# A change to a kernel

A Trainium2 kernel in raw Bass. Each change is traced through the code before it is run; then its result is given, and at the end why.

## The inputs

From the reference program:

~~~python
kernel_name = 'mk_decoder_postln_d1_seqx_r4_7f9eba'
~~~

The reference program's inputs, by name, type and shape:

~~~text
x: float32 [32, 112, 256]
ctx_1024: float32 [32, 375, 256]
mask_BxSxS2_ff0: float32 [32, 112, 375]
L0_attn_norm1_w: float32 [256]
L0_attn_in_proj_w: float32 [1064, 256]
L0_attn_conv_w: float32 [544, 1, 4]
L0_attn_conv_b: float32 [544]
L0_attn_A_param: float32 [8, 16]
L0_attn_dt_bias: float32 [8]
L0_attn_D_skip: float32 [8]
L0_attn_out_proj_w: float32 [256, 512]
L0_attn_out_proj_b: float32 [256]
L0_attn_norm2_w: float32 [256]
L0_attn_fc1_w: float32 [1024, 256]
L0_attn_fc1_b: float32 [1024]
L0_attn_fc2_w: float32 [256, 1024]
L0_attn_fc2_b: float32 [256]
L0_xattn_ln_g: float32 [256]
L0_xattn_ln_b: float32 [256]
L0_xattn_cln_g: float32 [256]
L0_xattn_cln_b: float32 [256]
L0_xattn_Wq: float32 [256, 1024]
L0_xattn_Wkv: float32 [256, 128]
L0_xattn_Wout: float32 [1024, 256]
L0_xattn_W1: float32 [256, 2048]
L0_xattn_W2: float32 [1024, 256]
L0_ffn_w1: float32 [1024, 256]
L0_ffn_b1: float32 [1024]
L0_ffn_w2: float32 [256, 1024]
L0_ffn_b2: float32 [256]
~~~

## The kernel

This version passes the check below. Parts that the changes do not touch are left out, as marked.

~~~python
from contextlib import ExitStack
import numpy as np
import concourse.bass as bass
from concourse import mybir
FP32 = mybir.dt.float32
INT32 = mybir.dt.int32
FP16 = mybir.dt.float16
FP8 = mybir.dt.float8e4
ALU = mybir.AluOpType
ACT = mybir.ActivationFunctionType
B, S, D = 32, 112, 256
J = 375
GB = 4
NG = B // GB
# ... lines 15 to 26 left out
HA, DH = 16, 64
KA = HA * DH // 128
# ... lines 29 to 32 left out
LOG1P = [float(c) for c in np.polynomial.chebyshev.Chebyshev.interpolate(
    lambda w: np.log1p(w) / w, 10, domain=[1e-9, 1]).convert(kind=np.polynomial.Polynomial).coef]
class Count:
    def __init__(self, sem, per, first=0, apart=None):
        self.sem, self.per, self.first, self.apart = sem, per, first, apart
    def value(self, i, k):
        return i * self.per + (k + self.first)
def hold(eng, count, i, k=0, apart=None):
    v = count.value(i, k)
    if isinstance(v, int) and v <= 0:
        return
    eng.wait_ge(count.sem, v)
    if apart is not None:
        eng.sem_inc(apart, 1)
# ... lines 47 to 71 left out
def mixer(nc, ctx0, PS, ident, i_in, x_dram, xm_dram, bc_roots, w):
    sb = Arena(nc, SCAN_AT)
# ... lines 74 to 103 left out
    sb = Arena(nc, MIXED_AT)
# ... lines 105 to 122 left out
    def count(name, per):
        return Count(ctx0.enter_context(nc.semaphore(name)), per)
# ... lines 125 to 130 left out
    ew = PS[:, 7, 0:T]
# ... lines 132 to 185 left out
    def bank(n):
        return PS[:, n, :]
# ... lines 188 to 195 left out
    def sync(sp, early_loads):
        def tokens_in(i):
            sp.dma_start(X[:, i % XR, :, :], x_dram[i * GB:(i + 1) * GB, :, :].rearrange("b s d -> s b d")).then_inc(x_in[i % XR].sem, 16)
        def tokens_out(i):
            sp.wait_ge(b_out.sem, b_out.value(i, GB))
            sp.dma_start(xm_dram[i * GB:(i + 1) * GB, :, :].rearrange("b s d -> s b d"), x1[:, i % XR, :, :]).then_inc(x_out[i % XR].sem, 16)
# ... lines 202 to 208 left out
        sp.dma_start(ident[:, :], w["ident"]).then_inc(i_in, 16)
# ... lines 210 to 235 left out
    def tensor(pe, column_means):
        def turn_tokens(i):
# ... lines 238 to 243 left out
            for k in range(KD):
                for b in range(GB):
                    last = pe.transpose(bank(tokens_at(i) + k)[:, b * S:(b + 1) * S], xs[:, b, k * 128:(k + 1) * 128], ident[0:S, 0:S])
            last.then_inc(a_xt.sem, 1)
        def in_tile(n, to):
            for k in range(KD):
                last = pe.matmul(to, w_in[:, k, n * 128:(n + 1) * 128], xa[:, k, :], start=(k == 0), stop=(k == KD - 1))
# ... lines 251 to 280 left out
        def turn_u(i):
            pe.wait_ge(a_si.sem, a_si.value(i, a_si.per))
            for b in range(GB):
                if b == 3:
                    pe.wait_ge(a_uTc.sem, a_uTc.value(i, 1))
                for k in range(KI):
                    last = pe.transpose(bank(b % 3)[0:S, k * 128:(k + 1) * 128], ua[:, k, b * S:(b + 1) * S], ident[:, :])
                last.then_inc(a_uT.sem, 1)
        def scan(i):
# ... lines 290 to 302 left out
            for b in range(GB):
# ... lines 304 to 307 left out
                for j in range(NQ):
                    rows, at = (j + 1) * Q, slice(j * HG * Q, (j + 1) * HG * Q)
                    for c in range(2):
                        for g in range(2):
                            part = slice(64 * g, 64 * g + 64)
                            last = pe.matmul(bank(2 * (b % 2) + g)[0:rows, at], Rb[part, c, b, j * S:j * S + rows], Lm[part, c, b * NQ + j, :, :],
# ... lines 314 to 332 left out
        def turn_mixed(i):
            pe.wait_ge(b_nv.sem, b_nv.value(i, b_nv.per))
            for k in range(KD):
                for b in range(GB):
                    last = pe.transpose(bank(turned_at(i) + k)[:, b * S:(b + 1) * S], xs[:, b, k * 128:(k + 1) * 128], ident[0:S, 0:S])
# ... lines 338 to 416 left out
    def scalar(act):
# ... lines 418 to 487 left out
        def heads(i, part):
            if part == 0:
                act.wait_ge(a_L.sem, a_L.value(i, 2))
                hold(act, b_mt, i - 1, b_mt.per)
            for n in range(2 * part, 2 * part + 2):
# ... lines 493 to 565 left out
    def vector(dve, mean_weights, centred):
        def roots(i):
# ... lines 568 to 716 left out
        def tiles(i):
# ... lines 718 to 724 left out
            roots(i)
# ... lines 726 to 735 left out
        dve.memset(PS[:, 0:4, :], 0.0).then_inc(s_psum.sem, 1)
# ... lines 737 to 867 left out
        pool.wait_ge(s_acol.sem, 2)
        chain(0)
        right(0)
        for i in range(NG):
            if i + 1 < NG:
                chain(i + 1)
                right(i + 1)
            if i + 1 == NG:
                pool.wait_ge(s_w2.sem, 5 * 16)
            residuals_b(i)
    return sync, tensor, scalar, vector, gpsimd
ROWS = 128
NP = HA // 2 * S // ROWS
STEPS = GB * NP
U = 2 * STEPS
NV = 4
NB = 2
SLOT = 4
MISC = (6, 7, 5)
SEATS = len(MISC)
XB = 2
RESULT, TOKENS, TOKENS_FIRST, FINAL = (12, 13, 16), (20, 23, 24), (16, 17, 20), {STEPS - 2: (0,), STEPS - 1: (1, 2)}
BLK = 32
RB = ROWS // BLK
# ... lines 892 to 900 stand in the diff
TH = GH * S
HLN = 3 * GH + 1 + RSQRT
def schedule():
    at = {(p, s): [] for p in range(STEPS) for s in "XY"}
    for n, p in enumerate(OUT_AT):
        at[p, "Y"].append(("out", n // 4, n % 4))
    for n, s in enumerate("XY"):
        at[11, s].append(("back", n))
        at[17, s].append(("ftoken", n))
        at[25 + n, "Y"].append(("down", n))
        at[26, s].append(("token", n))
    for f in range(KH):
        at[GATE_AT[f], "X"].append(("gate", f))
        at[VALUE_AT[f], "Y"].append(("value", f))
    for n in range(KH):
        at[UP_AT[n], "Y"].append(("up", n))
    for b in range(GB):
        at[(b - 1) % GB * NP + NP - 2, "X"].insert(0, ("kv", b))
    at[STEPS - 1, "Y"] += [("query", n) for n in range(QUERIES)]
    for n in range(QUERIES, KA):
        at[n - QUERIES, "X"].append(("query", n))
    return at
def schedule_first(at):
    first = {place: [piece for piece in at[place] if piece[0] not in ("gate", "value")] for place in at}
    tiles = [(kind, f) for f in range(KH) for kind in ("gate", "value")]
    for n, piece in enumerate(tiles):
# ... lines 927 to 940 left out
BEHIND = ([("out", c, n) for c in range(KD) for n in range(4)] + [("back", 0), ("back", 1), ("ftoken", 0), ("ftoken", 1)]
# ... lines 942 to 950 left out
class Seats:
    def __init__(self):
        body, opening = ([x for p in range(STEPS) for s in "XY" for x in at[p, s] if x[0] != "out" or x[2] == 3] for at in (AT, AT_FIRST))
        self.start, _ = self.places(STARTED)
        self.first, n0 = self.places([("start",) + x for x in STARTED] + [x for x in opening if x not in BEHIND])
        self.body, self.per = self.places(body)
        self.last, _ = self.places([x for x in body if x not in AHEAD])
# ... lines 958 to 964 left out
        return at, n
    def before(self, it, piece):
        k = seat(piece)
        if it < 0:
            return k, self.start[piece]
        if it == 0:
            return k, self.first[piece]
        if it == NG - 1:
            return k, self.base[k] + (NG - 1) * self.per[k] + self.last[piece]
        return k, it * self.per[k] + (self.base[k] + self.body[piece])
def norm_stats(dve, i, src, bn, mv, done, width, k0=0, ready=lambda b: None):
    for b in range(width):
        ready(b)
        dve.bn_stats(bn[:, b, :], src(b)).then_inc(done.sem, 1)
    for b in range(width):
        dve.wait_ge(done.sem, done.value(i, k0 + b + 1))
        dve.bn_aggr(mv[:, b, :], bn[:, b, :]).then_inc(done.sem, 1)
def norm_root(dve, i, mv, st, done, width, k0=0):
    v, y, t = st[:, 0:width], st[:, width:2 * width], st[:, 2 * width:3 * width]
    dve.wait_ge(done.sem, done.value(i, k0 + 2 * width))
    dve.tensor_scalar(v, mv[:, 0:width, 1], LN_EPS, None, ALU.add).then_inc(done.sem, 1)
    dve.wait_ge(done.sem, done.value(i, k0 + 2 * width + 1))
    rsqrt(dve, v, y, t, done, i, k0 + 2 * width + 1)
def norm_apply(dve, src, dst, mv, st, done, width):
# ... lines 989 to 995 stand in the diff
    fb1 = sb("f_b1", [128, KH])
    st = sb("x_st", [128, 64])
    bn = sb("x_bn", [128, 4 * GB, 6])
    mv = sb("x_mv", [128, 4 * GB, 2])
    kvb = sb("x_kvb", [128, 1])
    cgm = sb("x_cgm", [128, KD])
    wkv = sb("x_wkv", [128, KD, 2 * DH])
    X = sb("X", [S, XB, GB, D])
    wq = sb("x_wq", [128, KD, HA * DH])
    fb2 = sb("f_b2", [S, D])
    fw2q = sb("f_w2q", [128, KH, D], FP8)
    fb2q = sb("f_b2q", [S, D], FP16)
    xs = sb("x_xs", [S, GB, D])
    xn = sb("x_xn", [128, KD, T])
    qT = sb("x_qT", [128, GB, KA * S])
    ff = sb("x_ff", [128, KH, T])
    cT = sb("x_cT", [128, KD, J])
    rb = sb("x_rb", [128, J])
    kT = sb("x_kT", [128, 2, J])
    vT = sb("x_vT", [128, JW])
    va = sb("x_va", [128, 2, JC, DH])
    mk = sb("x_mk", [ROWS, SLOT, J])
    pr = sb("x_pr", [ROWS, 2 * SLOT, JW])
# ... lines 1019 to 1026 stand in the diff
    hq = sb("f_hq", [128, KH, T], FP8)
    oT = sb("x_oT", [128, KD, T])
    fxn = sb("f_xn", [128, KD, T])
    so = sb("x_so", [S, GB, D])
    OT.append(sb("x_OT1", [128, GB, KA * S]))
    wo = sb("x_wo", [128, KA, D])
    w2 = sb("x_w2", [128, KH, D])
    fw1 = sb("f_w1", [128, KD, HID])
    assert sb.at <= ARENA_END
    def count(name, per, first=0):
        return Count(ctx0.enter_context(nc.semaphore(name)), per, first, apart)
    ln_g, ln_b, cg, cb = (cols[:, 2 * n:2 * n + 2] for n in range(4))
    fw2 = ff[:, :, 0:D]
    oq = th[0:S, :, :].rearrange("p k t -> p (k t)").bitcast(FP16)[:, 0:GB * D].rearrange("p (b d) -> p b d", d=D)
    l_q = count("x_lq", 0)
    l_kv = count("x_lkv", 0)
    l_x = [count(f"x_lx{n}", 16) for n in range(XB)]
    l_w1 = count("x_lw1", 0)
    l_w2 = count("x_lw2", 0)
    l_up = count("f_lup", 0)
    l_down = count("f_ldown", 0)
    s_half = count("x_half", 0)
    s_q = count("f_q", 0)
    l_cx = count("x_lcx", 16 * GB)
# ... lines 1051 to 1057 stand in the diff
    w_mean = count("w_mean", 0)
    w_done = count("w_done", 0)
    l_mk = [count(f"x_lmk{n}", 16 * STEPS // SLOT) for n in range(SLOT)]
    full = [count(f"x_full{n}", 0) for n in range(SEATS)]
    free = [count(f"x_free{n}", 0) for n in range(SEATS)]
    seats = Seats()
    x_ln = count("x_ln", LN)
    x_th = count("x_th", KH)
    c_ln = count("c_ln", GB * CLN)
    c_v = count("c_v", GB)
    h_s = count("h_s", U)
    h_m = count("h_m", U)
    h_e = count("h_e", U)
    h_r = count("h_r", STEPS)
    h_n = count("h_n", U)
    h_t = count("h_t", U)
    h_o = count("h_o", NB * GB)
    o_c = count("o_c", 2 * GB)
    o_s = count("o_s", 2)
    o_ff = count("o_ff", 1)
    o_ln = count("o_ln", LN)
    f_s = count("f_s", 2, 1)
    f_ln = count("f_ln", LN)
    f_out = count("f_out", 16, 1)
# ... lines 1082 to 1087 left out
    t_fx = count("t_fx", 1)
    t_up = count("t_up", KH)
    t_hq = count("t_hq", KH)
    t_dn = count("t_dn", 1)
    t_s = count("t_s", 1)
    t_fl = count("t_fl", HLN)
    t_out = count("t_out", 16)
    def bank(n):
        return PS[:, n, :]
    def token(ap, i, b):
        return ap[:, i % XB, b, :]
    def vacant(eng, it, piece):
        k, n = seats.before(it, piece)
        if n > 0:
            eng.wait_ge(free[k].sem, n)
        return bank(MISC[k]), full[k].sem
    def filled(eng, it, piece):
        k, n = seats.before(it, piece)
        eng.wait_ge(full[k].sem, n + 1)
        return bank(MISC[k]), free[k].sem
    def emptied(eng, it, piece):
        k, n = seats.before(it, piece)
        eng.wait_ge(free[k].sem, n + 1)
    def back(i, p, n):
# ... lines 1112 to 1119 stand in the diff
        return slice(GH * h, GH * h + GH)
    def end_bank(h, c):
        if h == 0:
            return bank(5)[:, c * TH:(c + 1) * TH]
        return bank((5, 7)[c])[:, 0:TH]
    def held_by(it, b):
        return it + 1 if b == 0 else it
    def made_in(i, b):
        return i - 1 if b == 0 else i
    def early_loads(sp):
        sp.dma_start(cols[:, :], w["x_cols"]).then_inc(l_kv.sem, 16)
        sp.dma_start(wkv[:, :, :], w["x_wkv"]).then_inc(l_kv.sem, 16)
    def column_means(pe):
        pe.wait_ge(w_col.sem, 1)
        for k in range(KD):
            pe.matmul(bank(4)[:, 0:2 * DH], cgm[:, k:k + 1].to_broadcast([128, 128]), wkv[:, k, :], start=(k == 0), stop=(k == KD - 1))
        for k in range(KD):
            last = pe.matmul(bank(4)[:, 2 * DH:2 * DH + 1], wkv[:, k, :], cb[:, k:k + 1], start=(k == 0), stop=(k == KD - 1))
        last.then_inc(w_mean.sem, 1)
    def mean_weights(dve):
        dve.wait_ge(l_kv.sem, 2 * 16)
        dve.tensor_scalar(cgm[:, :], cg, 1.0 / D, None, ALU.mult).then_inc(w_col.sem, 1)
    def centred(dve):
        dve.wait_ge(w_mean.sem, 1)
        for k in range(KD):
            dve.scalar_tensor_tensor(out=wkv[:, k, :], in0=wkv[:, k, :], scalar=cg[:, k:k + 1], in1=bank(4)[:, 0:2 * DH],
                                     op0=ALU.mult, op1=ALU.subtract).then_inc(w_done.sem, 1)
        dve.tensor_copy(kvb[:, :], bank(4)[:, 2 * DH:2 * DH + 1]).then_inc(w_done.sem, 1)
    def sync(sp, mlp):
        def masks(i, p):
            b, r = divmod(p, NP)
            hold(sp, h_m, i, 2 * (p - SLOT) + 2)
            src = mask_dram[i * GB + b, Q * r:Q * r + ROWS, :]
            sp.dma_start(mk[:, p % SLOT, :], src).then_inc(l_mk[p % SLOT].sem, 16)
        def contexts(i, b):
# ... lines 1155 to 1178 stand in the diff
        def roots_in(i, b):
            sp.wait_ge(l_rs.sem, l_rs.value(i, 16 * (b + 1)))
            sp.dma_start(rb[:, :], roots_dram[:, :].rearrange("p t -> (p t)").unsqueeze(0).to_broadcast([128, J])).then_inc(l_rb.sem, 16)
        def tokens_in(i):
            sp.dma_start(X[:, i % XB, :, :], xm_dram[i * GB:(i + 1) * GB, :, :].rearrange("b s d -> s b d")).then_inc(l_x[i % XB].sem, 16)
        def group(it, first=False, last=False):
            for p in range(STEPS):
                if p == 13 and not first and not last:
                    sp.wait_ge(o_s.sem, o_s.value(it, 0))
                    tokens_in(it + 1)
                if p + 3 < STEPS:
# ... lines 1190 to 1197 stand in the diff
                    tokens_out(LAST)
                if first and p == MLP_NORM + 4:
                    for i in range(NG - XR, NG):
                        stored(i)
                    for dst, src in ((w2[:, :, :], w["x_w2"]), (wo[:, :, :], w["x_wo"])):
                        sp.dma_start(dst, src).then_inc(l_w2.sem, 16)
# ... lines 1204 to 1209 stand in the diff
                if r == 1:
                    filled(sp, made_in(it, b), ("kv", b))
                    turned_in(g, n)
                if r == 2:
                    roots_out(g, n)
                    if g + (n + 1) // GB < NG:
                        contexts(g + (n + 1) // GB, (n + 1) % GB)
# ... lines 1217 to 1223 stand in the diff
            sp.wait_ge(f_ln.sem, f_ln.value(i, LN))
            sp.dma_start(out_dram[i * GB:(i + 1) * GB, :, :].rearrange("b s d -> s b d"), so[:, :, :]).then_inc(f_out.sem, 16)
        tokens_out, stored, scanned, mixed = mlp
        stored(0)
        tokens_in(0)
        contexts(0, 0)
        scanned()
        sp.dma_start(wq[:, :, :], w["x_wq"]).then_inc(l_q.sem, 16)
        turned_in(0, 0)
        for p in range(3):
            masks(0, p)
        for dst, src in ((fw2[:, :, :], w["f_w2"]), (fb2[:, :], w["f_b2"])):
            sp.dma_start(dst, src).then_inc(l_down.sem, 16)
        stored(1)
        tokens_in(1)
        mixed()
        sp.dma_start(w1[:, :, :], w["x_w1"]).then_inc(l_w1.sem, 16)
        roots_out(0, 0)
# ... lines 1242 to 1253 stand in the diff
            sp.dma_start(out_dram[b0:b0 + GH, :, :].rearrange("b s d -> s b d"), xs[:, pair_of(h), :]).then_inc(t_out.sem, 16)
        sp.wait_ge(f_out.sem, f_out.value(NG - 1, 0))
        sp.wait_ge(t_out.sem, t_out.value(2, 0))
    def gpsimd(pool):
        pool.wait_ge(l_w2.sem, 2 * 16)
        pool.tensor_scalar(w2[:, :, :], w2[:, :, :], 0.5, None, ALU.mult).then_inc(s_half.sem, 1)
    def tensor(pe, mlp):
        def scores(i, p):
            b, r = divmod(p, NP)
            for n in range(2) if p == 0 else (p + 1,) if p < NP else ():
                emptied(pe, i - 1 if n < QUERIES or i == 0 else i, ("query", n))
            if r == 0:
                emptied(pe, made_in(i, b), ("kv", b))
            hold(pe, h_m, i, 2 * p - 2)
            for e in range(2):
                rows = slice(DH * e, DH * e + DH)
                pe.matmul(bank(2 * (p % 2) + e)[:, 0:J], qT[rows, b, r * ROWS:(r + 1) * ROWS], kT[rows, b % 2, :], start=True, stop=True).then_inc(h_s.sem, 1)
        def times_v(i, p):
            b, r = divmod(p, NP)
# ... lines 1273 to 1289 stand in the diff
            if n == 0:
                emptied(pe, it - 1, ("value", KH - 1))
                to, _ = vacant(pe, it, ("out", c, 3))
            if c == 0 and n == 2:
                pe.wait_ge(o_c.sem, o_c.value(it, 0))
            to = bank(MISC[2])
            for m in range(4 * n, 4 * n + 4):
                k, at = m % KA, slice(c * 128, (c + 1) * 128)
                lhs, rhs = (w2[:, k, at], ff[:, k, :]) if m < KH else (wo[:, k, at], OT[(it - 1) % 2][:, :, k * S:(k + 1) * S])
                last = pe.matmul(to[:, 0:T], lhs, rhs, start=(m == 0), stop=(m == KA + KH - 1))
            if c == KD - 1 and n == 1:
                last.then_inc(o_ff.sem, 1)
            if n == 3:
                last.then_inc(full[2].sem, 1)
        def up_tile(it, piece, weights, at, moving):
            to, done = vacant(pe, it, piece)
            for k in range(KD):
                last = pe.matmul(to[:, 0:T], weights[:, k, at:at + 128], moving[:, k, :], start=(k == 0), stop=(k == KD - 1))
            last.then_inc(done, 1)
        def tokens(it, piece, src):
            to, done = vacant(pe, it, piece)
            k = piece[-1]
            for b in range(GB):
                last = pe.transpose(to[:, b * S:(b + 1) * S], src[:, b, k * 128:(k + 1) * 128], ident[0:S, 0:S])
            last.then_inc(done, 1)
        def part(it, piece):
            kind, n = piece[0], piece[-1]
            if kind == "out":
                out_part(it, piece[1], n)
            elif kind == "back":
# ... lines 1320 to 1322 left out
                to, done = vacant(pe, it, piece)
                for b in (2 * n, 2 * n + 1):
                    for c in range(KD):
                        at = (b % 2) * D + c * 128
                        last = pe.transpose(to[0:S, at:at + 128], oT[:, c, b * S:(b + 1) * S], ident[:, :])
                last.then_inc(done, 1)
            elif kind == "token":
# ... lines 1330 to 1332 left out
            elif kind == "query":
# ... lines 1334 to 1337 left out
            elif kind == "gate":
                up_tile(it, piece, w1, HID + n * 128, xn)
            elif kind == "value":
                up_tile(it, piece, w1, n * 128, xn)
            elif kind == "ftoken":
# ... lines 1343 to 1345 left out
            elif kind == "up":
# ... lines 1347 to 1350 left out
            elif kind == "down":
# ... lines 1352 to 1354 left out
                to, done = vacant(pe, it, piece)
                for b in range(2):
                    at = (2 * n + b) * S
                    for k in range(KH):
                        last = pe.matmul(to[0:S, b * D:(b + 1) * D], hq[:, k, at:at + S], fw2q[:, k, :], start=(k == 0), stop=(k == KH - 1))
                last.then_inc(done, 1)
            elif kind == "kv":
                pe.wait_ge(c_ln.sem, c_ln.value(held_by(it, n), CLN * (n + 1)))
                to, done = vacant(pe, it, piece)
                for k in range(KD):
                    last = pe.matmul(to[:, 0:J], wkv[:, k, :], cT[:, k, :], start=(k == 0), stop=(k == KD - 1))
                last.then_inc(done, 1)
        def group(it, first=False, last=False):
            for p in range(STEPS):
# ... lines 1369 to 1371 left out
                if p >= LAG or not first:
                    times_v(*back(it, p, LAG))
# ... lines 1374 to 1398 left out
        def end_back(h):
# ... lines 1400 to 1404 left out
            for b in range(GH):
                for c in range(KD):
                    at = b * D + c * 128
                    last = pe.transpose(bank(6)[0:S, at:at + 128], oT[:, c, (GH * h + b) * S:(GH * h + b + 1) * S], ident[:, :])
            last.then_inc(t_bk.sem, 1)
        def end_turn(h):
            to = bank((6, 5)[h])
            pe.wait_ge(t_ln.sem, t_ln.value(h, HLN))
            for k in range(KD):
                for b in range(GH):
                    at = k * TH + b * S
                    last = pe.transpose(to[:, at:at + S], xs[:, GH * h + b, k * 128:(k + 1) * 128], ident[0:S, 0:S])
# ... lines 1417 to 1446 left out
        def parts(it, p, slot, first, last):
            if first and p == W1_AT and slot == "X":
                pe.wait_ge(l_w1.sem, 16)
            for piece in (AT_FIRST if first else AT)[p, slot]:
                if not (first and piece in BEHIND) and not (last and piece in AHEAD):
                    part(it, piece)
        hidden_tile, gelus_done, down_token, result_taken = mlp
        pe.wait_ge(l_q.sem, 16)
        for piece in START:
# ... lines 1456 to 1460 left out
            part(-1, piece)
        gelus_done()
        group(0, first=True)
# ... lines 1464 to 1467 left out
        for it in range(1, NG - 1):
# ... lines 1469 to 1471 left out
        times_v(NG - 1, STEPS - 4)
# ... lines 1473 to 1475 left out
        times_v(NG - 1, STEPS - 1)
# ... lines 1477 to 1482 left out
    def scalar(act, mlp):
        def exps(i, p):
            for e in range(2):
                k = 2 * (p % SLOT) + e
                act.wait_ge(h_m.sem, h_m.value(i, 2 * p + e + 1))
                act.activation(pr[:, k, 0:J], pr[:, k, 0:J], ACT.Exp, scale=-1.0, bias=mx[:, k:k + 1], accum_out=sums[:, k:k + 1]).then_inc(h_e.sem, 1)
        def scaled(i, p):
            k = 2 * (p % SLOT)
            act.wait_ge(h_r.sem, h_r.value(i, p + 1))
            for e in range(2):
                act.activation(pr[:, k + e, 0:J], pr[:, k + e, 0:J], ACT.Copy, scale=rc[:, k + e:k + e + 1]).then_inc(h_n.sem, 1)
        def heads_out(i, p):
            b, r = divmod(p, NP)
            if r == 3 and b == 0 and i >= 2:
                filled(act, i - 1, ("out", KD - 1, 3))
            if r in (3, NP - 1):
                at, n = (0, 4 * ROWS) if r == 3 else (4 * ROWS, (NP - 4) * ROWS)
                act.wait_ge(h_o.sem, h_o.value(i, batch(p) + 1))
                act.activation(OT[i % 2][:, b, at:at + n], bank(4)[:, 0:n], ACT.Copy).then_inc(o_c.sem, 1)
        def part(it, piece):
            kind, n = piece[0], piece[-1]
            if kind == "token":
# ... lines 1505 to 1508 left out
            elif kind == "query":
# ... lines 1510 to 1512 left out
                act.activation(qT[:, :, n * S:(n + 1) * S], src[:, 0:T].rearrange("p (b s) -> p b s", s=S), ACT.Copy,
                               scale=float(DH) ** -0.5).then_inc(done, 1)
            elif kind == "gate":
# ... lines 1516 to 1518 left out
                if n >= 2:
                    emptied(act, it, ("gate", n - 2))
                act.activation(th[:, n % 2, :], src[:, 0:T], ACT.Tanh, scale=0.5).then_inc(x_th.sem, 1)
            elif kind == "ftoken":
                src, done = filled(act, it, piece)
                act.activation(fxn[:, n, :], src[:, 0:T], ACT.Copy).then_inc(done, 1)
            elif kind == "up":
                src, done = filled(act, it, piece)
                if n == 0 and it > 1:
                    filled(act, it - 1, ("down", 1))
                act.activation(hq[:, n, :], src[:, 0:T], ACT.Relu, bias=fb1[:, n:n + 1], saturate=False).then_inc(done, 1)
            elif kind == "kv":
                src, done = filled(act, it, piece)
                hold(act, h_s, held_by(it, n), 2 * NP * (n - 1))
                act.activation(kT[0:DH, n % 2, :], src[0:DH, 0:J], ACT.Identity, bias=kvb[0:DH, :])
                act.wait_ge(c_v.sem, c_v.value(held_by(it, n), n + 1))
                act.activation(kT[DH:2 * DH, n % 2, :], src[0:DH, 0:J], ACT.Identity, bias=kvb[0:DH, :]).then_inc(done, 1)
            elif kind == "out" and n == 3:
                src, done = filled(act, it, piece)
                if piece[1] == 0 and it > 1:
                    filled(act, it - 1, ("back", 1))
                act.activation(oT[:, piece[1], :], src[:, 0:T], ACT.Copy).then_inc(done, 1)
        def parts(it, p, slot, first, last):
            for piece in (AT_FIRST if first else AT)[p, slot]:
                if not (first and piece in BEHIND) and not (last and piece in AHEAD):
# ... lines 1544 to 1552 stand in the diff
                parts(it, p, "Y", first, last)
                if last and p >= STEPS - 2:
                    end_out(0, p - (STEPS - 2))
        def end_out(h, c):
            if h == 0 and c == 0:
                filled(act, NG - 1, ("back", 1))
            act.wait_ge(t_o.sem, t_o.value(h, c + 1))
            act.activation(half(oT[:, c, :], h), end_bank(h, c), ACT.Copy).then_inc(t_oT.sem, 1)
        def end_turned(h):
            act.wait_ge(t_ft.sem, t_ft.value(h, 1))
            act.activation(half(fxn[:, :, :], h), bank((6, 5)[h])[:, 0:KD * TH].rearrange("p (k t) -> p k t", k=KD), ACT.Copy).then_inc(t_fx.sem, 1)
        def end_up(h, n0, n1):
            for n in range(n0, n1):
                if h == 0 and n == 0:
                    filled(act, NG - 1, ("down", 1))
                act.wait_ge(t_up.sem, t_up.value(h, n + 1))
                act.activation(half(hq[:, n, :], h), bank(n % 4)[:, 0:TH], ACT.Relu, bias=fb1[:, n:n + 1], saturate=False).then_inc(t_hq.sem, 1)
        act.wait_ge(l_kv.sem, 2 * 16)
        act.wait_ge(w_done.sem, KD + 1)
        for piece in START:
            if piece[0] == "mlp":
                mlp(piece[1])
            else:
                part(-1, piece)
        group(0, first=True)
        act.wait_ge(l_up.sem, 2 * 16)
        for it in range(1, NG - 1):
            group(it)
        group(NG - 1, last=True)
        scaled(NG - 1, STEPS - 1)
        heads_out(NG - 1, STEPS - 4)
        end_turned(0)
        end_up(0, 0, KH)
        heads_out(NG - 1, STEPS - 1)
        for c in range(KD):
            end_out(1, c)
        end_turned(1)
        end_up(1, 0, KH)
    def vector(dve, mlp):
        x_bn, c_bn, o_bn, f_bn = (bn[:, GB * n:GB * n + GB, :] for n in range(4))
        x_mv, c_mv, o_mv, f_mv = (mv[:, GB * n:GB * n + GB, :] for n in range(4))
        x_st, c_st, o_st, f_st = (st[:, 16 * n:16 * n + 12] for n in range(4))
        def highest(i, p):
            k = 2 * (p % SLOT)
            dve.wait_ge(l_mk[p % SLOT].sem, l_mk[p % SLOT].value(i, 16 * (p // SLOT + 1)))
            for e in range(2):
                u = 2 * p + e
                dve.wait_ge(h_s.sem, h_s.value(i, u + 1))
                hold(dve, h_t, i, u + 1 - 2 * SLOT)
                dve.tensor_tensor_reduce(pr[:, k + e, 0:J], bank(2 * (p % 2) + e)[:, 0:J], mk[:, p % SLOT, :], -1.0, 3.0e38, ALU.add, ALU.min,
                                         mx[:, k + e:k + e + 1]).then_inc(h_m.sem, 1)
        def divide(i, p):
            k = 2 * (p % SLOT)
# ... lines 1606 to 1619 stand in the diff
                dve.wait_ge(l_cx.sem, l_cx.value(i, 16 * (b + 1)))
                norm_stats(dve, i, lambda t: cx[:, t, :], c_bn[0:JP], c_mv[0:JP], c_ln, JT, CLN * b)
            elif stage == 1:
                norm_root(dve, i, c_mv[0:JP], c_st[0:JP], c_ln, JT, CLN * b)
            else:
                dve.wait_ge(l_ct.sem, l_ct.value(i, 16 * (b + 1)))
                dve.wait_ge(l_rb.sem, l_rb.value(i, 16 * (b + 1)))
                for k in range(KD):
                    dve.tensor_tensor(cT[:, k, :], cT[:, k, :], rb[:, :], ALU.mult).then_inc(c_ln.sem, 1)
        def tokens_norm(it, stage):
            i = it + 1
            if stage == 0:
                dve.wait_ge(l_x[i % XB].sem, l_x[i % XB].value(i // XB + 1, 0))
                norm_stats(dve, i, lambda b: token(X, i, b), x_bn[0:S], x_mv[0:S], x_ln, GB)
            elif stage == 1:
                norm_root(dve, i, x_mv[0:S], x_st[0:S], x_ln, GB)
            else:
                if it >= 0:
                    filled(dve, it - 1, ("token", 1))
                norm_apply(dve, lambda b: token(X, i, b), lambda b: xs[:, b, :], x_mv[0:S], x_st[0:S], x_ln, GB)
        def result_norm(i, stage):
            if stage == 0:
                norm_stats(dve, i, lambda b: so[:, b, :], o_bn[0:S], o_mv[0:S], o_ln, GB, ready=lambda b: dve.wait_ge(o_s.sem, o_s.value(i, b // 2 + 1)))
            elif stage == 1:
# ... lines 1644 to 1654 left out
        def part(it, piece):
            kind, n = piece[0], piece[-1]
            if kind == "gate":
# ... lines 1658 to 1662 left out
            elif kind == "value":
# ... lines 1664 to 1666 left out
            elif kind == "kv":
                src, _ = filled(dve, it, piece)
                dve.tensor_scalar(vT[DH:2 * DH, 0:J], src[DH:2 * DH, 0:J], kvb[DH:2 * DH, :], None, ALU.add).then_inc(c_v.sem, 1)
                dve.wait_ge(c_v.sem, c_v.value(held_by(it, n), n + 1))
                last = n - 1 if n > 0 else GB - 1
                if held_by(it, n) > 0 or n > 0:
                    at = held_by(it, n) if n > 0 else held_by(it, n) - 1
                    dve.wait_ge(l_va[last % 2].sem, l_va[last % 2].value(at, VPARTS * 16 * (last // 2 + 1)))
                dve.transpose(vT[0:DH, :], vT[DH:2 * DH, :]).then_inc(c_t.sem, 1)
            elif kind == "back":
# ... lines 1677 to 1683 left out
            elif kind == "down":
# ... lines 1685 to 1694 left out
        def end_norm(h, stage):
            bn_h, mv_h, st_h = o_bn[0:S, pair_of(h), :], o_mv[0:S, pair_of(h), :], o_st[0:S, 6 * h:6 * h + 6]
            if stage == 0:
                norm_stats(dve, h, lambda b: xs[:, GH * h + b, :], bn_h, mv_h, t_ln, GH)
            elif stage == 1:
                norm_root(dve, h, mv_h, st_h, t_ln, GH)
            else:
                norm_apply(dve, lambda b: xs[:, GH * h + b, :], lambda b: xs[:, GH * h + b, :], mv_h, st_h, t_ln, GH)
        def end_down(h):
            dve.wait_ge(t_dn.sem, t_dn.value(h, 1))
            o = oq[:, pair_of(h), :]
            dve.tensor_tensor(o, bank((6, 7)[h])[0:S, :].rearrange("p (b d) -> p b d", d=D), fb2q[:, :].unsqueeze(1).to_broadcast([S, GH, D]), ALU.add).then_inc(t_s.sem, 1)
            dve.wait_ge(t_s.sem, t_s.value(2 * h, 1))
            dve.tensor_tensor(xs[:, pair_of(h), :], o, xs[:, pair_of(h), :], ALU.add).then_inc(t_s.sem, 1)
            dve.wait_ge(t_s.sem, t_s.value(2 * h, 2))
            bn_h, mv_h, st_h = f_bn[0:S, pair_of(h), :], f_mv[0:S, pair_of(h), :], f_st[0:S, 6 * h:6 * h + 6]
            norm_stats(dve, h, lambda b: xs[:, GH * h + b, :], bn_h, mv_h, t_fl, GH)
            norm_root(dve, h, mv_h, st_h, t_fl, GH)
            norm_apply(dve, lambda b: xs[:, GH * h + b, :], lambda b: xs[:, GH * h + b, :], mv_h, st_h, t_fl, GH)
        def parts(it, p, slot, first, last):
            for piece in (AT_FIRST if first else AT)[p, slot]:
                if not (first and piece in BEHIND) and not (last and piece in AHEAD):
                    part(it, piece)
        def group(it, first=False, last=False):
# ... lines 1719 to 1727 stand in the diff
                at = TOKENS_FIRST if first else TOKENS
                if p in at and not last:
                    tokens_norm(it, at.index(p))
                if first and p in MLP_SUM:
                    result_half(MLP_SUM.index(p))
                if first and p == MLP_SUM[1]:
                    result_mean()
                if first and p == MLP_ROOT:
                    roots_result(LAST, 3)
                if first and p == MLP_NORM:
                    normed_result(LAST)
                if first and p == 5:
                    dve.wait_ge(l_down.sem, 2 * 16)
                    dve.tensor_copy(fw2q[:, :, :], fw2, saturate=False).then_inc(s_q.sem, 1)
                    dve.tensor_copy(fb2q[:, :], fb2[:, :]).then_inc(s_q.sem, 1)
                    dve.wait_ge(s_q.sem, 2)
                parts(it, p, "X", first, last)
                parts(it, p, "Y", first, last)
                if not first and p in RESULT:
# ... lines 1747 to 1752 stand in the diff
        dve.sem_inc(f_out.sem, f_out.first)
        scaled_last, results, roots_result, normed_result, result_half, result_mean = mlp
        tokens_norm(-1, 0)
        tokens_norm(-1, 1)
        scaled_last()
        tokens_norm(-1, 2)
        for stage in range(2):
            context_norm(-1, 0, stage)
        results()
        context_norm(-1, 0, 2)
        roots_result(LAST - 1, 2)
        normed_result(LAST - 1)
        part(-1, ("kv", 0))
        context_norm(0, 1, 0)
        group(0, first=True)
# ... lines 1768 to 1778 stand in the diff
        end_back(1)
        for stage in range(3):
            end_norm(1, stage)
        end_down(1)
    return sync, tensor, scalar, vector, gpsimd, early_loads, column_means, mean_weights, centred
def program(nc, x, ctx_dram, ctx_turned, mask_dram, w, out):
# ... lines 1785 to 1790 stand in the diff
        apart = ctx.enter_context(nc.semaphore("waits_apart"))
# ... lines 1792 to 1798 stand in the diff
            att[0](sp, mix[0](sp, att[5]))
        @block.tensor
        def _(pe):
            att[1](pe, mix[1](pe, att[6]))
        @block.scalar
        def _(act):
            att[2](act, mix[2](act))
        @block.vector
        def _(dve):
            att[3](dve, mix[3](dve, att[7], att[8]))
        @block.gpsimd
        def _(pool):
            mix[4](pool)
            att[4](pool)
def lay_out(inp):
    f = {k: np.asarray(v) for k, v in inp.items()}
    out = {}
    def ktiles(a):
        return a.reshape(-1, 128, a.shape[1]).transpose(1, 0, 2)
    def cols(a):
        return a.reshape(-1, 128).T
    def rows(a):
        return np.broadcast_to(a[None, :], (S, a.shape[0]))
    wi = f["L0_attn_in_proj_w"]
# ... lines 1823 to 1844 left out
    out["ident"] = np.eye(128, dtype=np.float32)
# ... lines 1846 to 1857 left out
def kernel(**inputs):
# ... lines 1859 to 1862 left out
    def given(name, a):
        arrays[f"in_{name}"] = np.ascontiguousarray(a)
        return nc.dram_tensor(f"in_{name}", a.shape, mybir.dt.from_np(a.dtype), kind="ExternalInput").ap()
# ... lines 1866 to 1868 left out
    turned = given("context_turned", context.transpose(0, 2, 1))
# ... lines 1870 to 1872 left out
    out = nc.dram_tensor("out", (B, S, D), FP32, kind="ExternalOutput").ap()
    program(nc, x, context, turned, mask, w, out)
    return run_bass_kernel_spmd(nc, [arrays], core_ids=[0]).results[0]["out"]
~~~

## The check

Each version is built for the chip and then run in the instruction-level simulator with its race detector on. The run must end, and the outputs must be finite and agree with the reference within bounds. A version can fail by a data race, a semaphore race, a deadlock, NaN or inf, wrong values, a read of memory that it has not written, or a refusal by the build. The simulator fills memory that was never written with NaN and refuses most reads of bytes that still belong to an earlier tile. The race detector takes semaphore waits and drains, with what follows from them, as order. Queue order serves between TensorE's matmuls and transposes, except in the row-tile case below; on another engine it does not order a compute instruction's write after an earlier compute instruction's read, whatever the distance. It also counts as data races, when nothing orders them, two engines on one PSUM bank and 32-partition quadrant, reads included; two matmuls from different row tiles of one tiling mode into one bank and quadrant; and two Pool instructions in which different Q7 cores both read or both write the same 16 partitions, the cores being counted from each operand's start partition. A wait on an engine's compute instruction covers its earlier compute instructions. Most reads of SBUF or PSUM bytes last written under another tensor's name are refused, padding included.

## Change 1, to the kernel above

~~~diff
--- before.py
+++ after.py
@@ -892,9 +892,10 @@
 JC = 3
 JW = RB * JC * BLK
 LAG = 5
-PARTS = RB * RB
+SW = 2 * JW
 CONTEXT = (0, 1, 4)
-VPARTS = DH // BLK * RB
+VPARTS = DH // BLK
+STAGES = 3
 CROOT = 2 * JT + 1 + RSQRT
 CLN = CROOT + KD
 GH = GB // 2
@@ -989,7 +990,7 @@
     y = st[:, width:2 * width]
     for b in range(width):
         dve.tensor_scalar(dst(b), src(b), mv[:, b, 0:1], y[:, b:b + 1], ALU.subtract, ALU.mult).then_inc(done.sem, 1)
-def attention(nc, ctx0, PS, apart, ident, xm_dram, ctx_dram, ctx_turned, roots_dram, mask_dram, out_dram, w):
+def attention(nc, ctx0, PS, apart, ident, xm_dram, ctx_dram, ctx_turned, roots_dram, turned_dram, values_dram, mask_dram, out_dram, w):
     sb = Arena(nc, ARENA_AT)
     cx = sb("x_cx", [JP, JT, D])
     cols = sb("x_cols", [128, 8])
@@ -1019,8 +1020,8 @@
     mx = sb("x_mx", [ROWS, 2 * SLOT])
     sums = sb("x_sum", [ROWS, 2 * SLOT])
     rc = sb("x_rc", [ROWS, 2 * SLOT])
-    blocks = [sb(f"x_blk{n}", [ROWS, JW * 2 * width]) for n, width in enumerate((NV, NP - NV))]
-    pT = sb("x_pT", [128, JW * 2 * NV])
+    blocks = sb("x_blk", [ROWS, STAGES, SW])
+    pT = [sb(f"x_pT{n}", [128, RB, width, JC, 2, BLK]) for n, width in enumerate((NV, NP - NV))]
     OT = [sb("x_OT0", [128, GB, KA * S])]
     w1 = sb("x_w1", [128, KD, 2 * HID])
     th = sb("x_th", [128, 2, T])
@@ -1051,7 +1052,9 @@
     l_ct = count("x_lct", 16 * GB)
     l_va = [count(f"x_lva{n}", VPARTS * 16 * GB // 2) for n in range(2)]
     c_t = count("c_t", GB)
-    l_pt = count("x_lpt", 16 * PARTS * NB * GB)
+    l_ps = [count(f"x_lps{n}", 0) for n in range(2)]
+    l_pt = count("x_lpt", 16 * RB * NB * GB)
+    l_vs = count("x_lvs", 16 * VPARTS * GB)
     l_rs = count("x_lrs", 16 * GB)
     l_rb = count("x_lrb", 16 * GB)
     w_col = count("w_col", 0)
@@ -1112,8 +1115,10 @@
         return (i, p - n) if p >= n else (i - 1, p - n + STEPS)
     def batch(p):
         return p // NP * NB + p % NP // NV
-    def width_of(n):
-        return 2 * (NV if n % 2 == 0 else NP - NV)
+    def told(eng, sems, i, p):
+        m = i * STEPS + p
+        if m >= 0:
+            eng.wait_ge(sems[m % 2].sem, 16 * (m // 2 + 1))
     def half(ap, h):
         return ap[..., h * TH:(h + 1) * TH]
     def pair_of(h):
@@ -1155,24 +1160,34 @@
             sp.dma_start(cx[:, :, :], ctx_dram[i * GB + b, :, :].rearrange("(p t) d -> p t d", p=JP)).then_inc(l_cx.sem, 16)
         def turned_in(i, b):
             sp.dma_start(cT[:, :, :], ctx_turned[i * GB + b, :, :].rearrange("(k p) j -> p k j", p=128)).then_inc(l_ct.sem, 16)
+        def values_out(i, b):
+            sp.wait_ge(c_t.sem, c_t.value(i, b + 1))
+            for k in range(DH // BLK):
+                sp.dma_start(values_dram[:, :, k, :].rearrange("q y x -> y q x"),
+                             vT[BLK * k:BLK * k + BLK, :].rearrange("p (q x) -> p q x", q=RB)).then_inc(l_vs.sem, 16)
         def values_in(i, b):
-            sp.wait_ge(c_t.sem, c_t.value(i, b + 1))
+            sp.wait_ge(l_vs.sem, l_vs.value(i, 16 * VPARTS * (b + 1)))
             hold(sp, h_o, i, NB * (b - 1))
             for k in range(DH // BLK):
-                for q in range(RB):
-                    sp.dma_start(va[BLK * q:BLK * q + BLK, b % 2, :, BLK * k:BLK * k + BLK],
-                                 vT[BLK * k:BLK * k + BLK, q * JC * BLK:(q + 1) * JC * BLK].rearrange("p (t d) -> p t d", d=BLK)).then_inc(l_va[b % 2].sem, 16)
-        def turned_across(i, p):
+                sp.dma_start(va[:, b % 2, :, BLK * k:BLK * k + BLK],
+                             values_dram[:, :, k, :].rearrange("q y (t x) -> (q y) t x", x=BLK)).then_inc(l_va[b % 2].sem, 16)
+        def blocks_out(i, p):
+            m = i * STEPS + p
+            sp.wait_ge(h_t.sem, h_t.value(i, 2 * p + 2))
+            if p % NP in (0, NV):
+                hold(sp, h_o, i, batch(p) - 1)
+            sp.dma_start(turned_dram[batch(p) % NB][:, :, p % NP % NV, :].rearrange("q p x -> p q x"),
+                         blocks[:, m % STAGES, :].rearrange("p (q x) -> p q x", q=RB)).then_inc(l_ps[m % 2].sem, 16)
+        def blocks_in(i, p):
             if p % NP not in (NV - 1, NP - 1):
                 return
             n = batch(p)
-            part = JC * BLK * width_of(n)
-            sp.wait_ge(h_t.sem, h_t.value(i, 2 * p + 2))
-            hold(sp, h_o, i, n)
-            for r in range(RB):
-                for q in range(RB):
-                    sp.dma_start(pT[BLK * q:BLK * q + BLK, r * part:(r + 1) * part],
-                                 blocks[n % 2][BLK * r:BLK * r + BLK, q * part:(q + 1) * part]).then_inc(l_pt.sem, 16)
+            for k in (p - 1, p):
+                told(sp, l_ps, i, k)
+            hold(sp, h_o, i, n - 1)
+            for q in range(RB):
+                sp.dma_start(pT[n % NB][BLK * q:BLK * q + BLK].rearrange("p r s t w b -> p r (s t w b)"),
+                             turned_dram[n % NB][q].rearrange("(r a) s x -> a r (s x)", a=BLK)).then_inc(l_pt.sem, 16)
         def roots_out(i, b):
             sp.wait_ge(c_ln.sem, c_ln.value(i, CLN * b + CROOT))
             sp.dma_start(roots_dram[:, :], st[0:JP, 16 + JT:16 + 2 * JT]).then_inc(l_rs.sem, 16)
@@ -1190,8 +1205,10 @@
                     masks(it, p + 3)
                 elif not last:
                     masks(it + 1, p + 3 - STEPS)
+                if p >= 2 or not first:
+                    blocks_out(*back(it, p, 2))
                 if p >= 3 or not first:
-                    turned_across(*back(it, p, 3))
+                    blocks_in(*back(it, p, 3))
                 if first and p == 3:
                     tokens_out(LAST - 1)
                 if first and p == MLP_NORM + 2:
@@ -1204,6 +1221,8 @@
                     for dst, src in ((fw1[:, :, :], w["f_w1"]), (fb1[:, :], w["f_b1"])):
                         sp.dma_start(dst, src).then_inc(l_up.sem, 16)
                 b, r = divmod(p, NP)
+                if r == 0 and not (first and b == 0):
+                    values_in(it, b)
                 if last and b == GB - 1:
                     continue
                 n, g = (b + 1) % GB, it + (b + 1) // GB
@@ -1217,7 +1236,7 @@
                 if r == 3:
                     roots_in(g, n)
                 if r == NP - 1:
-                    values_in(g, n)
+                    values_out(g, n)
             if not first:
                 result(it - 1)
         def result(i):
@@ -1242,12 +1261,16 @@
         contexts(0, 1)
         roots_in(0, 0)
         tokens_out(LAST - 2)
+        values_out(0, 0)
         values_in(0, 0)
         group(0, first=True)
         for it in range(1, NG - 1):
             group(it)
         group(NG - 1, last=True)
-        turned_across(NG - 1, STEPS - 1)
+        for p in (STEPS - 2, STEPS - 1):
+            blocks_out(NG - 1, p)
+            blocks_in(NG - 1, p - 1)
+        blocks_in(NG - 1, STEPS - 1)
         for h in range(2):
             b0 = (NG - 1) * GB + GH * h
             sp.wait_ge(t_fl.sem, t_fl.value(h, HLN))
@@ -1273,17 +1296,16 @@
             if r not in (NV - 1, NP - 1):
                 return
             m = batch(p)
-            pe.wait_ge(l_pt.sem, l_pt.value(i, 16 * PARTS * (m + 1)))
+            pe.wait_ge(l_pt.sem, l_pt.value(i, 16 * RB * (m + 1)))
             if r == NV - 1:
                 pe.wait_ge(l_va[b % 2].sem, l_va[b % 2].value(i, VPARTS * 16 * (b // 2 + 1)))
                 hold(pe, o_c, i, 2 * b)
             else:
                 pe.wait_ge(o_c.sem, o_c.value(i, 2 * b + 1))
             n = r % NV + 1
-            turned = pT[:, 0:JW * width_of(m)].rearrange("p (r t w b) -> p r t w b", r=RB, t=JC, b=BLK)
             for t in range(JC):
                 for e in range(2):
-                    last = pe.matmul(bank(4)[DH * e:DH * e + DH, 0:n * ROWS], va[:, b % 2, t, :], turned[:, :, t, e::2, :].rearrange("p r n b -> p n r b"),
+                    last = pe.matmul(bank(4)[DH * e:DH * e + DH, 0:n * ROWS], va[:, b % 2, t, :], pT[m % NB][:, :, :, t, e, :].rearrange("p r s b -> p s r b"),
                                      start=(t == 0), stop=(t == JC - 1))
             last.then_inc(h_o.sem, 1)
         def out_part(it, c, n):
@@ -1544,9 +1566,9 @@
                     part(it, piece)
         def group(it, first=False, last=False):
             for p in range(STEPS):
-                exps(it, p)
                 if p >= 1 or not first:
                     scaled(*back(it, p, 1))
+                exps(it, p)
                 if p >= LAG or not first:
                     heads_out(*back(it, p, LAG))
                 parts(it, p, "X", first, last)
@@ -1606,14 +1628,12 @@
             dve.wait_ge(h_e.sem, h_e.value(i, 2 * p + 2))
             dve.reciprocal(rc[:, k:k + 2], sums[:, k:k + 2]).then_inc(h_r.sem, 1)
         def turn(i, p):
-            n, r = batch(p), p % NP
-            w = width_of(n)
-            if r in (0, NV):
-                hold(dve, l_pt, i, 16 * PARTS * (n - 1))
-            to = blocks[n % 2][:, :].rearrange("p (c w b) -> p c w b", w=w, b=BLK)
+            m = i * STEPS + p
+            told(dve, l_ps, 0, m - STAGES)
+            to = blocks[:, m % STAGES, :].rearrange("p (c w b) -> p c w b", w=2, b=BLK)
             for e in range(2):
                 dve.wait_ge(h_n.sem, h_n.value(i, 2 * p + e + 1))
-                dve.transpose(to[:, :, 2 * (r % NV) + e, :], pr[:, 2 * (p % SLOT) + e, :].rearrange("p (c b) -> p c b", b=BLK)).then_inc(h_t.sem, 1)
+                dve.transpose(to[:, :, e, :], pr[:, 2 * (p % SLOT) + e, :].rearrange("p (c b) -> p c b", b=BLK)).then_inc(h_t.sem, 1)
         def context_norm(it, b, stage):
             i = held_by(it, b)
             if stage == 0:
@@ -1719,9 +1739,7 @@
             for p in range(STEPS):
                 highest(it, p)
                 if p >= 1 or not first:
-                    divide(*back(it, p, 1))
-                if p >= 2 or not first:
-                    turn(*back(it, p, 2))
+                    turn(*back(it, p, 1))
                 b, r = divmod(p, NP)
                 if r in CONTEXT and not (last and b == GB - 1) and not (first and p == 0):
                     context_norm(it, (b + 1) % GB, CONTEXT.index(r))
@@ -1747,6 +1765,7 @@
                     result_norm(it - 1, RESULT.index(p))
                 for stage in FINAL.get(p, ()) if not first else ():
                     final_norm(it - 1, stage)
+                divide(it, p)
         dve.memset(vT[DH:2 * DH, J:JW], 0.0)
         dve.memset(pr[:, :, J:JW], 0.0)
         dve.sem_inc(f_s.sem, f_s.first)
@@ -1768,11 +1787,9 @@
         for it in range(1, NG - 1):
             group(it)
         group(NG - 1, last=True)
-        turn(NG - 1, STEPS - 2)
+        turn(NG - 1, STEPS - 1)
         end_back(0)
-        divide(NG - 1, STEPS - 1)
         end_norm(0, 0)
-        turn(NG - 1, STEPS - 1)
         end_norm(0, 1)
         end_norm(0, 2)
         end_down(0)
@@ -1785,6 +1802,8 @@
     xm = nc.dram_tensor("x_mixed", (B, S, D), FP32, kind="Internal").ap()
     bc_roots = nc.dram_tensor("bc_roots", (S, 2 * GB), FP32, kind="Internal").ap()
     roots = nc.dram_tensor("context_roots", (JP, JT), FP32, kind="Internal").ap()
+    turned_blocks = [nc.dram_tensor(f"turned_blocks{n}", (RB, ROWS, width, JC * 2 * BLK), FP32, kind="Internal").ap() for n, width in enumerate((NV, NP - NV))]
+    turned_values = nc.dram_tensor("turned_values", (RB, BLK, DH // BLK, JC * BLK), FP32, kind="Internal").ap()
     with ExitStack() as ctx:
         ident = ctx.enter_context(nc.sbuf_tensor("ident", [128, 128], FP32))
         i_in = ctx.enter_context(nc.semaphore("i_in"))
@@ -1792,7 +1811,7 @@
         ctx.enter_context(nc.sbuf_tensor("arena", [128, ARENA_END - ARENA_AT], mybir.dt.int8))
         PS = ctx.enter_context(nc.psum_tensor("ps", [128, 8, 512], FP32))
         mix = mixer(nc, ctx, PS, ident, i_in, x, xm, bc_roots, w)
-        att = attention(nc, ctx, PS, apart, ident, xm, ctx_dram, ctx_turned, roots, mask_dram, out, w)
+        att = attention(nc, ctx, PS, apart, ident, xm, ctx_dram, ctx_turned, roots, turned_blocks, turned_values, mask_dram, out, w)
         block = ctx.enter_context(nc.Block())
         @block.sync
         def _(sp):
~~~

### Trace

1. Hunks in order.
- Constants: PARTS goes, SW=768 and STAGES=3 arrive, VPARTS goes from 8 to 2.
- `attention` gains `turned_dram` and `values_dram`.
- `blocks` becomes [128,3,768]; `pT` becomes two tensors, widths 4 and 3.
- Semaphores: `l_ps` (two), `l_pt` resized, `l_vs` new. `told` replaces `width_of`.
- Sync: `values_out`/`values_in`, `blocks_out`/`blocks_in`, and their places in `group` and the tail.
- Tensor: the `l_pt` count and the moving operand.
- Scalar: `scaled` goes before `exps`.
- Vector: `turn` uses `told`, runs one step behind, and `divide` moves to the end of the step.
- Program: internal DRAM tensors.

2. Numbers: NP = 8*112/128 = 7, STEPS = 28, RB = 4, JW = 384, batches per group 8. SBUF floats per partition: old 3072+2304+3072 = 8448, new 2304+3072+2304 = 7680. The arena shrinks.

3. Values layout. `vT[BLK*k...]` seen as y, q, x with x = 96 goes to `values_dram[q,y,k,x]`. The read `"q y (t x) -> (q y) t x"` has strides q = 32*192 and y = 192, so (q y) merges. It fills `va[32q+y, b%2, t, 32k+x]`, the old placement. All partition motion is on dim 0 of the SBUF side.

4. Values counts. Two DMAs add 32 to `l_vs` per batch, matching `16 * VPARTS * (b + 1)`. `l_va` gets 32 per batch and 64 per group per parity, matching `VPARTS * 16 * GB // 2`. Can the next `values_out` overwrite DRAM still being read? It waits on `c_t`, whose transpose first waits on `l_va` of the preceding batch. That read is therefore complete. `values_in` at r = 0 holds on `h_o` 2(b-1), so the `va` slot's batch b-2 is finished. In the last group it stands before `continue`, so b = 3 is loaded.

5. Probability layout. A `blocks` slot is (c 12, w 2, b 32). With c = 3q+t, each q part is 192 long, as (t w b). `blocks_out` writes `[q, p, s, 192]`; `blocks_in` reads one q as `a r (s x)` into `pT[32q+a]` as r, (s t w b). The matmul operand `[:, :, :, t, e, :]` rearranged to p s r b has three free dims and n*128 columns, with n = 4 or 3. Layout and shapes agree.

6. DRAM block reuse. `turned_dram[batch % 2]` is rewritten at r = 0 or 4 under `hold(sp, h_o, i, batch(p) - 1)`. That means batch-2 was multiplied, after TensorE waited for its `l_pt`. This closes on that hold.

7. `l_pt` sharing: can batch n's loads start while batch n-1's are pending? `blocks_in(n)` itself, beside its `told` waits, holds only on `h_o` n-1. In the loop, however, SP step s first runs `blocks_out(s-2)`, the first step of batch n+1, whose hold is `h_o` ≥ n. Batch n-1 is then consumed, so it closes there. In the tail, batch 7 at p = 27 has no following `blocks_out`, and beside its `told` waits for p = 26 and 27 only `h_o` ≥ 6 is required, so batch 6 need not have been multiplied yet. Whether the scalar tail's `t_o` wait supplies an order depends on TensorE lines left out. This stays open.

8. Scalar and vector order. At step p the Vector engine does `highest(p)`, `turn(p-1)`, pieces, `divide(p)`. The Scalar engine does `scaled(p-1)`, `exps(p)`, pieces. `scaled(p-1)` needs `divide(p-1)`, issued at the previous step's end; `turn(p-1)` needs that `scaled`; `divide(p)` needs `exps(p)`, which follows `scaled`. No cycle appears. `rc` slot p%4 is free, since `scaled(p-4)` was waited for through `h_n` in `turn(p-4)`. `highest(p)` holds on `h_t` for four steps back before reusing `pr`.

9. Staging slots: `turn` runs `told(dve, l_ps, 0, m - STAGES)`. For m = 3 this is index 0: `sems[0] >= 16`. For m = 4 it is `sems[1] >= 16`, and for m = 5 `sems[0] >= 32`. `blocks_out(m)` increments `l_ps[m % 2]` by 16. There are three slots but two semaphores.

10. First trips. `blocks_out(0)`, at SP step 2, adds to `l_ps[0]`. `blocks_out(1)`, at SP step 3, adds to `l_ps[1]`. `blocks_out(2)`, at SP step 4, adds to `l_ps[0]` again. It is gated by `h_t` ≥ 6, from `turn(2)`, whose `told` index is -1 and therefore waits for nothing. Does anything require DMA 0 to be complete before DMA 2 is issued?
- `masks` waits on `h_m`, and at SP step 4 needs only `highest(3)`, which the Vector engine issues before `turn(2)`.
- The first SP wait on `l_ps` is in `blocks_in(3)` at SP step 6, for indices 2 and 3.
- `roots_out` and `contexts` concern other buffers; their shown waits are on `c_ln` and similar counts, none raised by DMA 0.
- `turn(3)`, which does wait for index 0, comes later on the Vector queue than `turn(2)` and does not gate `blocks_out(2)`.
So DMAs 0 and 2 can be in flight on one semaphore while `turn(3)` waits for 16.

11. Does the SP queue order them? The Trainium skill, in "DMA: Bandwidth & Descriptors", says completion is not FIFO per issuing engine, and that two in-flight DMAs sharing a semaphore let a wait pass before the first has landed. DMA 2's increments can meet the wait intended for DMA 0. `turn(3)` would then overwrite slot 0 while DMA 0 reads it.

12. Middle trip, m = 5: the wait is `sems[0] >= 32`, meant for index 2. `blocks_out(4)` needs `turn(4)`, which waited only for index 1, and stands before `blocks_in(3)` in SP step 6. Index 4 can thus meet the wait for index 2. In general turn(m) waits for m-3, while m-1 has the same parity and is gated only by `turn(m-1)`, whose wait names m-4. The last trip, m = 223, has the same distances.

13. Ranking. Layout, space, values and block reuse close. The `l_ps` pairing fails on shown lines from `turn(3)` of the first group on every schedule's ordering graph, and the tail `l_pt` doubt comes much later. The slot overwrite is a consequence of the ambiguous wait, so the forecast is a semaphore race on `l_ps`.

Verdict before the run: it fails with a semaphore race (chance of passing: 8 in 100).

### Result

The version failed with a semaphore race.

~~~text
SemaphoreRace: DVE (I-13217) waits for semaphore $175 x_lps0 >= 16, which can be met by SP (I-244) (incremented it to 16) and also by SP (I-259) (incremented it to 32): on hardware the wait may pass after either.
~~~

## Trying a fix

Steps 9 and 10 found it: DVE's wait for $175 x_lps0 >= 16 is `turn(3)`, and SP's I-244 and I-259 match `blocks_out` of steps 0 and 2. `blocks_out` must order each write after the one before it on its count. Step 7's tail doubt on `l_pt`, if it is a fault, needs the same order.

~~~diff
--- before.py
+++ after.py
@@ -1175,4 +1175,5 @@
             m = i * STEPS + p
             sp.wait_ge(h_t.sem, h_t.value(i, 2 * p + 2))
+            told(sp, l_ps, i, p - 2)
             if p % NP in (0, NV):
                 hold(sp, h_o, i, batch(p) - 1)
@@ -1186,4 +1187,5 @@
                 told(sp, l_ps, i, k)
             hold(sp, h_o, i, n - 1)
+            hold(sp, l_pt, i, 16 * RB * n)
             for q in range(RB):
                 sp.dma_start(pT[n % NB][BLK * q:BLK * q + BLK].rearrange("p r s t w b -> p r (s t w b)"),
~~~

Each `l_ps` increment now follows the earlier one of its parity, so the waits of `turn` and `blocks_in` are unambiguous while three slots stay. The `l_pt` hold lets the last batch load only after the one before has landed. Both new waits are on transfers already issued by SP, so no cycle should come of them, and no count or space changes. The remaining risk is a fault the first one hid, such as the arena's shifted addresses against left-out mixer tensors. Chance of passing: 70 in 100.

The patched version passed the check.

The run confirms that with both holds the semaphore race is gone; the patched version was not run on a chip. The `told` line cures the fault and gives up overlap between `blocks_out` writes two steps apart. A semaphore per slot is another place to mend. The try says `l_pt` "needs the same order"; no run showed that need, which rests on left-out TensorE lines, and neither hunk was tested alone.

## Why change 1 failed

Of equal increments such as these, one that a wait did not count must be ordered after that wait or after the increments it counted; the race detector's message applies this. Before the change, `hold(sp, h_o, i, n)` kept a batch's `l_pt` increments behind TensorE's use of the one before. On a chip, mixed completions could release `turn(3)` to overwrite slot 0 while DMA 0 still reads it; that harm follows from the Trainium skill's DMA page and was not run.

The trace in hindsight. The cause was reached in steps 9 to 11. One step is false. Step 12 says DMA m-1 is "gated only by `turn(m-1)`" and extends this to m = 223. Some trips have another gate: `blocks_in(3)` waits for index 3 before `blocks_out(5)`, so `turn(6)` is safe. Likewise `blocks_in` for p = 24 waits for index 220 before `blocks_out` of index 222, which protects m = 223. Trips m = 3 and m = 5 stay exposed.

Step 7's tail doubt on `l_pt` rests partly on TensorE lines left out. The patched version orders those loads with its own hold, so its pass does not tell whether the doubt was a fault.

To carry over. When a ring of staging slots is drained by DMAs, compare the number of slots that may be in flight with the number of completion semaphores. For each wait, on first and later trips alike, check that every increment it does not count is ordered after that wait or after the increments it counts. DMAs that one wait counts together need no order among themselves for that wait.
